# A change to a kernel

A Trainium2 kernel in raw Bass. Each change is traced through the code before it is run; then its result is given, and at the end why.

## The inputs

From the reference program:

~~~python
kernel_name = 'mk_flamingo_gated_d1_seqx_r4_c88f54'
~~~

The reference program's inputs, by name, type and shape:

~~~text
x: float32 [32, 112, 256]
ctx_1024: float32 [32, 375, 256]
g_xattn: float32 [1]
g_ffn: float32 [1]
L0_xattn_Wq: float32 [256, 256]
L0_xattn_bq: float32 [256]
L0_xattn_Wk: float32 [256, 256]
L0_xattn_bk: float32 [256]
L0_xattn_Wv: float32 [256, 256]
L0_xattn_bv: float32 [256]
L0_xattn_Wo: float32 [256, 256]
L0_xattn_bo: float32 [256]
L0_xattn_w1: float32 [64, 3]
L0_xattn_b1: float32 [64]
L0_xattn_w2: float32 [64, 64]
L0_xattn_b2: float32 [64]
L0_xattn_w3: float32 [1, 64]
L0_xattn_b3: float32 [1]
L0_ffn_w_gate: float32 [1024, 256]
L0_ffn_w_up: float32 [1024, 256]
L0_ffn_w_down: float32 [256, 1024]
~~~

## The kernel

This version passes the check below. Parts that the changes do not touch are left out, as marked.

~~~python
import math
from contextlib import ExitStack
import concourse.bass as bass
from concourse import mybir
F32 = mybir.dt.float32
BF16 = mybir.dt.bfloat16
ALU = mybir.AluOpType
ACT = mybir.ActivationFunctionType
AX = mybir.AxisListType
B, SQ, SK, D = 32, 112, 375, 256
H, DK = 16, 16
P = 128
C = D // P
# ... lines 14 to 22 left out
LOG_T_MIN, LOG_T_MAX = math.log(0.1), math.log(10.0)
EPS = 1e-5
ROUND = 1.5 * 2.0 ** 23
FLT_MAX = 3.4028234663852886e38
TWO_ONES = 1.0 + 0x3F80 / 2.0 ** 23
PARTS = 3
# ... lines 29 to 31 left out
SLOTS = 8
RING = 4
# ... lines 34 to 36 left out
SRING = 8
K_AHEAD = 2
Q_AHEAD = 2
V_LAG = 2
BACK = 26
O_LAG = 4
P_LAG = 5
# ... lines 44 to 49 stand in the diff
EARLY_GROUPS = EARLY_TILES // GROUP
TAILED = EARLY_GROUPS + 1
HRING, XRING, X_LAG, T_LAG, Y_LAG, YRING = 4, 8, 2, 3, 6, 4
# ... lines 53 to 55 left out
GROUPS = TILES // GROUP
TAIL = SLOTS * B + 2
def gated_block(nc, x_d, ctx_d, cst, out_d):
    qbounce = nc.dram_tensor("qbounce", (KRING, PARTS, DK * H, SQ), BF16).ap()
    x2_d = nc.dram_tensor("x2_dram", (B, SQ, D), F32).ap()
# ... lines 61 to 63 left out
    with es:
        def sb(name, shape, dt=F32):
            return es.enter_context(nc.sbuf_tensor(name, shape, dt))
# ... lines 67 to 70 left out
        wq, wk, wv, wo = (sb(f"w{n}_sb", [P, C, D]) for n in "qkvo")
        bq, bk = sb("bq_sb", [P, C]), sb("bk_sb", [P, C])
        bv, bo = sb("bv_sb", [P, D]), sb("bo_sb", [P, D])
        w1b = sb("w1b_sb", [P, 3, DH])
        w2t, w3b = sb("w2t_sb", [DH, DH]), sb("w3b_sb", [DH, P])
        b1, b2, b3 = sb("b1_sb", [DH, 1]), sb("b2_sb", [DH, 1]), sb("b3_sb", [P, 1])
# ... lines 77 to 88 stand in the diff
        qst = [sb(f"qst{i}", [MROW + PARTS, H, SQ], BF16) for i in range(KRING)]
        vas = sb("va", [P, VRING, KC, H, VW])
        va = [vas[:, i] for i in range(VRING)]
        sumk, sumq = sb("sumk", [P, SRING, C]), sb("sumq", [P, SRING, C])
        nm = sb("nm", [SQ, RING, H])
        nmp, nmr, nmt = sb("nmp", [SQ, PARTS, H], BF16), sb("nmr", [SQ, H]), sb("nmt", [PARTS * H, SQ], BF16)
        ex = sb("ex", [P, 4, SK])
        stats = sb("stats", [SQ, RING, H, 6])
# ... lines 97 to 107 stand in the diff
        LN_REST = LN_GROUPS[-1][1]
        PAIRS = (B - LN_REST) // 2
        x_in_pt = pt[0:SQ, :, :, :].rearrange("s a c q -> s (a c q)")
        passing = [x2[:, :, :], xt[0:SQ, :, :], xm[:, :, :]]
        def x_row(b):
            return x_in_pt[:, b * D:(b + 1) * D]
        FW = D * F // P
        gf, tgf, tgd = sb("gf_sb", [P, 1]), sb("tgf", [P, 1]), sb("tgd", [P, 1])
        raw_in_va = vas[:, :, :, :, :].rearrange("p i c h v -> p (i c h v)")
        wraw = [pt[:, :, :, :].rearrange("p a c q -> p (a c q)")[:, 0:FW], raw_in_va[:, 0:FW], raw_in_va[:, FW:2 * FW]]
# ... lines 118 to 124 stand in the diff
        hmax, hsc, hinv, ysc = sb("hmax", [P, TILES]), sb("hsc", [P, TILES]), sb("hinv", [P, TILES]), sb("ysc", [P, TILES])
        xl = ctxt[:, 2:4].rearrange("p i c k -> p (i c k)")[:, 0:2 * GROUP * D].rearrange("p (i g d) -> p i g d", i=2, g=GROUP)
        fxn = ex[:, :, :].rearrange("p a k -> p (a k)")[:, 0:2 * GROUP * D].rearrange("p (i g d) -> p i g d", i=2, g=GROUP)
        fxq = qp[:, :, :, :, :].rearrange("p i r c q -> p (i r c q)")[:, 0:2 * GROUP * D].rearrange("p (i g d) -> p i g d", i=2, g=GROUP)
        in_kp = kp[:, :, :, :, :].rearrange("p i c r k -> p (i c r k)")
        in_kf = kf.ap().bitcast(BF16).rearrange("p c k -> p (c k)")
        in_ctx = ctxt.ap().bitcast(BF16).rearrange("p i c k -> p i (c k)")[:, 4]
        room_at = [0]
        def roomy(ring, elements, bf16=False):
            first = room_at[0]
# ... lines 135 to 137 left out
            scale = 2 if bf16 else 1
# ... lines 139 to 160 left out
        p_m = ps("p_m", [P, 512])
        RIDE, RIDE_H, RIDE_G = SK, H // 4 * SQ, H // 4 * SQ + 2 * H
        ride = [p_s[i][:, :, RIDE:RIDE + SQ] for i in range(2)]
# ... lines 164 to 195 left out
        s_xn, s_xt, s_xtc = sem("s_xn"), sem("s_xt"), sem("s_xt_copied")
        s_kmm, s_kc, s_kx, s_kp2 = (sem(f"s_k_{i}") for i in ("projected", "copied", "split_chain", "split"))
        s_qmm, s_qc, s_qs, s_qx, s_qp2 = (sem(f"s_q_{i}") for i in ("projected", "copied", "summed", "split_chain", "split"))
# ... lines 199 to 201 left out
        s_qd = sem("s_q_in_dram")
# ... lines 203 to 205 left out
        s_h1, s_g1, s_h2, s_g2, s_h3, s_lt, s_ltx, s_c = (sem(f"s_mlp_{i}") for i in ("h1", "g1", "h2", "g2", "h3", "logt", "clip", "c"))
        s_st, s_e2, s_pv, s_oc = sem("s_scores_t"), sem("s_exp2"), sem("s_pv"), sem("s_o_copied")
        s_ob, s_rl, s_on, s_onx, s_ong = (sem(f"s_o_{i}") for i in ("back", "recip", "normed", "guard_chain", "guarded"))
# ... lines 209 to 217 left out
        s_ag, s_gx, s_gr, s_gq, s_gt, s_gc, s_gs = (sem(f"s_f_x_{i}") for i in ("means", "chain", "rounded", "quant", "transposed", "copied", "scales"))
# ... lines 219 to 235 left out
        FIRST_STACK, X2_AT = -10, -8
        REST_VAR, REST_SQRT, REST_RSTD = 6 * SLOTS + 6, 6 * SLOTS + 7, 7 * SLOTS + 1
        def ln_group(x):
            return next(i for i, (first, end) in enumerate(LN_GROUPS) if first <= x < end)
        def pair_at(t, lag):
            j, off = divmod(t - PAIR_AT - lag, 3)
            return j if off == 0 and 0 <= j < PAIRS else None
        def count(per_batch, n, extra=0):
            return per_batch * n + extra
        def ring_count(per_use, n, ring):
            return per_use * (n // ring + 1)
        ORDER = ["V2", "Q", "K0", "OP", "K1", "OB", "V0", "V1"]
        OF = {"Q": Q_AHEAD, "V0": -V_LAG, "V1": -V_LAG, "V2": -V_LAG - 1, "OP": -P_LAG, "K0": K_AHEAD, "K1": K_AHEAD, "OB": -O_LAG}
        FIRST, FIRST_KEYS = 2, {-16: (0, 0), -14: (0, 1), -12: (1, 0), -10: (1, 1)}
# ... lines 250 to 260 stand in the diff
            }[piece]
        def before(piece, n):
            at = ORDER.index(piece)
            while n >= -K_AHEAD:
# ... lines 265 to 267 left out
                if n >= -K_AHEAD and active(ORDER[at], n) and not (ORDER[at] in ("K0", "K1") and n + K_AHEAD < FIRST):
# ... lines 269 to 271 left out
            return 2 * t + i + 1
        def pair_of(n):
# ... lines 274 to 285 stand in the diff
        IDLE = {TILES: 2, TILES + 3: 1}
        LATE_AT = {10: TAILED, 13: TAILED + 1}
# ... lines 288 to 292 left out
        def group_at(t, lag):
            i, odd = divmod(t - X_AT - lag, 2)
# ... lines 295 to 304 left out
        def _(sp):
# ... lines 306 to 309 left out
            def load_w(dst, name, done):
                sp.dma_start(dst[:, :, :], cst[name].rearrange("(c p) o -> p c o", p=P)).then_inc(done, 16)
            def load_x(i):
                first, end = LN_GROUPS[i]
                sp.dma_start(x_in_pt[:, first * D:end * D].rearrange("s (b d) -> s b d", d=D), x_d[first:end].rearrange("b s d -> s b d")).then_inc(s_xs[i], 16)
# ... lines 315 to 326 left out
            def stack_first():
                for i, part in sorted(enumerate(K_STACK), key=lambda s: s[1]):
                    if i == part:
                        sp.wait_ge(*((s_kx, 1), (s_kx, 3), (s_kp2, 1))[part])
                    if i == 1:
                        bounce_q(0)
                    dst = kst[0][i * DK:(i + 1) * DK].rearrange("d (h c) k -> d h c k", c=C)[:, :, 0, 0:SK]
                    sp.dma_start(dst, kp[:, 0, 0, part, :]).then_inc(s_kst[0], 16)
            def stack_k(f, c):
                sp.wait_ge(s_kp2, count(2, f, c + 1))
                for i, part in enumerate(K_STACK):
# ... lines 338 to 346 stand in the diff
                for g in range(GROUP):
                    k = GROUP * i + g
                    sp.dma_start(xl[:, i % 2, g, :], x2_rows[P * k:P * (k + 1)]).then_inc(s_gl[i % 2], 16)
            def slot(t):
                n, p = divmod(t, SLOTS)
# ... lines 352 to 355 left out
                    load_ctx(n + 3)
                if p == 3 and 0 <= n - 1 < B:
# ... lines 358 to 366 stand in the diff
                    m = n - 4
                    if m >= 2:
# ... lines 369 to 371 left out
                    sp.dma_start(xm[:, m % 2, :], x_d[m]).then_inc(s_xm[m % 2], 16)
                if p == 5 and 0 <= n - P_LAG < B:
# ... lines 374 to 379 stand in the diff
                    if f >= KRING:
                        sp.wait_ge(s_st, count(2 * SLOTS, f - KRING, 2 * SLOTS))
# ... lines 382 to 384 left out
                if p == 7 and 0 <= f < B:
                    sp.wait_ge(s_qd, count(16, f, 16))
                    for row, first in ((0, 0), (3, 1), (5, 2)):
                        src = qbounce[f % KRING][first:PARTS].rearrange("r (d h) q -> (r d) (h q)", d=DK)
                        dst = qst[f % KRING][row * DK:(row + PARTS - first) * DK].rearrange("p h q -> p (h q)")
# ... lines 390 to 393 left out
                if 1 <= t - ROWS_AT + 1 < KRING:
                    if t == ROWS_AT:
                        sp.wait_ge(s_prp, PRP_ROWS)
                    sp.dma_start(kst[t - ROWS_AT + 1][MROW:MROW + PARTS], kst[0][MROW:MROW + PARTS]).then_inc(s_ones, 16)
# ... lines 398 to 433 left out
            for i in range(YRING):
                sp.wait_ge(s_out[i], 16 * (TILES // YRING))
        @block.gpsimd
        def _(pool):
            nc.gpsimd.memset(ones, 1.0).then_inc(s_prp, 1)
            pool.wait_ge(s_prp, PRP_ONES)
            nc.gpsimd.memset(stacks[0:MROW + PARTS, :, :, SK:SKP].rearrange("p i h k -> p (i h) k"), 0.0).then_inc(s_prp, 1)
            pool.wait_ge(s_prp, PRP_ONES + 1)
            nc.gpsimd.memset(room[MROW:MROW + PARTS, 0:H * SKP // 2], TWO_ONES).then_inc(s_prp, 1)
            pool.wait_ge(s_prp, PRP_ROWS)
            nc.gpsimd.memset(ln2[:, :], LN2).then_inc(s_prp, 1)
            pool.wait_ge(s_prp, PRP_LN2)
            def split_k(b, c):
# ... lines 447 to 451 left out
                hi, mid, lo = (kp[:, b % 2, c, i] for i in range(PARTS))
                done = count(6, b, 3 * c) if b == 0 else count(6, b, 3 * c - 3)
                nc.gpsimd.tensor_scalar(hi, kf[:, c], 1.0, 0.0, ALU.mult, ALU.add).then_inc(s_kx, 1)
                pool.wait_ge(s_kx, done + 1)
                nc.gpsimd.tensor_tensor(kf[:, c], kf[:, c], hi, ALU.subtract).then_inc(s_kx, 1)
                pool.wait_ge(s_kx, done + 2)
# ... lines 458 to 477 stand in the diff
                m, m5 = n - O_LAG, n - P_LAG
                if p == 0 and 0 <= n - 1 < B:
# ... lines 480 to 484 left out
                    nc.gpsimd.tensor_scalar(nmp[:, 0], src, 1.0, 0.0, ALU.mult, ALU.add).then_inc(s_mpx, 1)
                    pool.wait_ge(s_mpx, count(3, b, 1))
                    nc.gpsimd.tensor_tensor(nmr[:, :], src, nmp[:, 0], ALU.subtract).then_inc(s_mpx, 1)
                    pool.wait_ge(s_mpx, count(3, b, 2))
                    nc.gpsimd.tensor_scalar(nmp[:, 1], nmr[:, :], 1.0, 0.0, ALU.mult, ALU.add).then_inc(s_mpx, 1)
                    pool.wait_ge(s_mpx, count(3, b, 3))
                    nc.gpsimd.tensor_tensor(nmp[:, 2], nmr[:, :], nmp[:, 1], ALU.subtract).then_inc(s_mp, 1)
                if p == 1 and pair_of(n - 1):
                    j = (n - 1) // 2
# ... lines 494 to 500 stand in the diff
                    if m5 == 0:
                        pool.wait_ge(s_smallw, TGBO)
                    else:
# ... lines 504 to 511 stand in the diff
                    me, ve, mo, vo = sv[:, :, 1], sv[:, :, 2], sv[:, :, 4], sv[:, :, 5]
                    def upto(i):
# ... lines 514 to 519 left out
                    nc.gpsimd.tensor_scalar(fe[:, :], me, even / odd, 0.0, ALU.mult, ALU.add).then_inc(s_fx, 1)
                    nc.gpsimd.tensor_tensor(fb[:, :], me, mo, ALU.subtract).then_inc(s_fx, 1)
                    upto(1)
                    nc.gpsimd.tensor_tensor(fa[:, :], fe[:, :], mo, ALU.add).then_inc(s_fx, 1)
                    upto(3)
                    nc.gpsimd.tensor_scalar(fe[:, :], fb[:, :], even * odd / SK, 0.0, ALU.mult, ALU.add).then_inc(s_fx, 1)
                    nc.gpsimd.tensor_tensor(fc[:, :], ve, vo, ALU.add).then_inc(s_fx, 1)
                    nc.gpsimd.tensor_tensor(prod[:, :, :], sumq[:, t0:t0 + 2, :], sumk[:, t0:t0 + 2, :], ALU.mult).then_inc(s_fx, 1)
                    upto(4)
                    nc.gpsimd.tensor_tensor(fe[:, :], fe[:, :], fb[:, :], ALU.mult).then_inc(s_fx, 1)
                    upto(6)
                    nc.gpsimd.tensor_tensor(prodm[:, :, :, :], prod[:, :, :].unsqueeze(2).to_broadcast([P, 2, HG, C]),
                                            hmask[:, :].unsqueeze(1).unsqueeze(3).to_broadcast([P, 2, HG, C]), ALU.mult).then_inc(s_fx, 1)
                    upto(7)
                    nc.gpsimd.tensor_tensor(fc[:, :], fc[:, :], fe[:, :], ALU.add).then_inc(s_fx, 1)
                if p == 4 and pair_of(n):
                    j = n // 2
                    pool.wait_ge(s_fr, j)
                    nc.gpsimd.tensor_tensor(fd[:, :], fa[:, :], fa[:, :], ALU.mult).then_inc(s_feat, 1)
# ... lines 539 to 546 stand in the diff
                        pool.wait_ge(s_xa[x % 2], ring_count(16, x - HOMED, 2))
                    nc.gpsimd.tensor_scalar(xn[:, :], xa[:, x % 2, :] if x >= HOMED else x_row(x), mv[:, x, 0:1], rstd[:, x:x + 1], ALU.subtract, ALU.mult).then_inc(s_xn, 1)
                if p == 4 and 0 <= n + K_AHEAD < B:
# ... lines 550 to 561 stand in the diff
                    nc.gpsimd.tensor_scalar(bo[:, :], bo[:, :], tg[:, 0:1], 0.0, ALU.mult, ALU.add).then_inc(s_smallw, 1)
                    for j, s in enumerate((1.0 / (SQ * SK), -1.0 / SQ, 1.0 / (SQ * (SK - 1.0) * (SK // 2) ** 2))):
                        nc.gpsimd.tensor_scalar(w1b[:, j], w1b[:, j], s, 0.0, ALU.mult, ALU.add).then_inc(s_smallw, 1)
                for h in range(2):
                    if t == SCALE_AT[0][h]:
                        pool.wait_ge(s_tn, TN_SCALE)
                        nc.gpsimd.tensor_scalar(wraw[0][:, in_half(h)], wraw[0][:, in_half(h)], wscale[:, 0:1], ROUND, ALU.mult, ALU.add).then_inc(s_sc0, 1)
                if t == UNCLIPPED_AT[2][1]:
                    pool.wait_ge(s_scl, 4)
                    nc.gpsimd.tensor_scalar(wq8[2][:, in_half(1)], wraw[2][:, in_half(1)], 1.0, -ROUND, ALU.mult, ALU.add).then_inc(s_raw2, 1)
# ... lines 572 to 587 left out
            def quant_group(i):
                pool.wait_ge(s_gr, count(1, i, 1))
                if i == 0:
                    pool.wait_ge(s_qd, 16 * B)
                if i >= 2:
                    pool.wait_ge(s_gt, count(1, i - 2, 1))
                nc.gpsimd.tensor_scalar(fxq[:, i % 2], fxn[:, i % 2], 1.0, -ROUND, ALU.mult, ALU.add).then_inc(s_gq, 1)
            def tile(s):
                n = s - 2
                if 0 <= n < TILES:
                    j = step_of(n)
                    if n == in_step(j)[0]:
                        first, end = n, n + len(in_step(j))
# ... lines 601 to 603 left out
                        nc.gpsimd.tensor_scalar(ysc[:, first:end], hsc[:, first:end], tgd[:, 0:1], 0.0, ALU.mult, ALU.add).then_inc(s_ysc, 1)
# ... lines 605 to 608 left out
                    nc.gpsimd.tensor_scalar(hq[n % HRING][:, half], hr[n % HRING][:, half], 1.0, -ROUND, ALU.mult, ALU.add).then_inc(s_hq, 1)
                n = s - Y_LAG - 1
                if 0 <= n < TILES - ON_DVE:
# ... lines 612 to 615 left out
                    nc.gpsimd.tensor_tensor(yo[n % YRING], ty[n % 2], xr[n % XRING], ALU.add).then_inc(s_yo, 1)
# ... lines 617 to 620 left out
        def _(dve):
            steps = [0]
            def chain(ins, done, at):
                steps[0] += 1
                ins.then_inc(done, 1)
                dve.wait_ge(done, at)
            def ln_stats(i):
                first, end = LN_GROUPS[i]
# ... lines 629 to 634 left out
                chain(last, s_ln, count(4, i, 2))
                chain(nc.vector.tensor_scalar(vpe[0:SQ, first:end], mv[:, first:end, 1], EPS, None, ALU.add), s_ln, count(4, i, 3))
            def ln_rstd(i):
                first, end = LN_GROUPS[i]
                dve.wait_ge(s_lnq, i + 1)
                chain(nc.vector.reciprocal(rstd[:, first:end], sdev[0:SQ, first:end]), s_ln, count(4, i, 4))
            ln_stats(0)
            ln_rstd(0)
            nc.vector.tensor_scalar(xn[:, :], x_row(0), mv[:, 0, 0:1], rstd[:, 0:1], ALU.subtract, ALU.mult).then_inc(s_xn, 1)
            dve.wait_ge(s_wq, 32)
# ... lines 645 to 656 stand in the diff
                chain(nc.vector.tensor_copy(hi, kf[:, 1]), s_kd, 1)
                chain(nc.vector.tensor_tensor(kf[:, 1], kf[:, 1], hi, ALU.subtract), s_kd, 2)
                chain(nc.vector.tensor_copy(mid, kf[:, 1]), s_kd, 3)
                dve.wait_ge(s_kp2, 1)
                nc.vector.tensor_tensor(lo, kf[:, 1], mid, ALU.subtract).then_inc(s_kp2, 1)
            def setup(t):
# ... lines 663 to 667 left out
                if t == -14:
# ... lines 669 to 672 left out
                    nc.vector.tensor_scalar(xn[:, :], x_row(1), mv[:, 1, 0:1], rstd[:, 1:2], ALU.subtract, ALU.mult).then_inc(s_xn, 1)
# ... lines 674 to 690 left out
                if t == REST_VAR:
                    dve.wait_ge(s_pag, PAIRS)
                    nc.vector.tensor_scalar(vpe[0:SQ, LN_REST:B], mv[:, LN_REST:B, 1], EPS, None, ALU.add).then_inc(s_ln, 1)
                if t == REST_RSTD:
                    dve.wait_ge(s_lnq, len(LN_GROUPS) + 1)
                    nc.vector.reciprocal(rstd[:, LN_REST:B], sdev[0:SQ, LN_REST:B]).then_inc(s_ln, 1)
            def slot(t):
                n, p = divmod(t, SLOTS)
                m, m5 = n - O_LAG, n - P_LAG
                def copy_v(b, ch):
# ... lines 701 to 705 left out
                    nc.vector.tensor_tensor(va[b % VRING][0:KEYS[ch], ch, :, 0:DK], p_m[0:KEYS[ch], 0:D].rearrange("k (h d) -> k h d", d=DK),
                                            bv[0:KEYS[ch], :].rearrange("k (h d) -> k h d", d=DK), ALU.add).then_inc(s_vc, 1)
                if p in V_COPY_AT:
                    ch, lag = V_COPY_AT[p]
                    if roomy_row(n - 1) and p in (0, 1):
                        if p == 0:
# ... lines 712 to 726 stand in the diff
                    if m5 >= 2:
                        dve.wait_ge(s_x2d[m5 % 2], ring_count(16, m5 - 2, 2))
                    nc.vector.scalar_tensor_tensor(out=x2[:, m5 % 2, :], in0=p_m[0:SQ, 0:D], scalar=tg[0:SQ, 0:1], in1=xm[:, m5 % 2, :],
                                                   op0=ALU.mult, op1=ALU.add).then_inc(s_x2, 1)
                if p == 6 and 0 <= m < B:
                    ob = p_m[0:SQ, 0:H * VW].rearrange("q (h v) -> q h v", v=VW)
                    dve.wait_ge(s_ob, count(1, m, 1))
                    nc.vector.reciprocal(rl[:, :], ob[:, :, DK]).then_inc(s_rl, 1)
                    dve.wait_ge(s_rl, count(1, m, 1))
                    if m > 0:
                        dve.wait_ge(s_ong, count(1, m))
                    nc.vector.tensor_tensor(on[:, :].rearrange("q (h d) -> q h d", d=DK), ob[:, :, 0:DK],
                                            rl[:, :].unsqueeze(2).to_broadcast([SQ, H, DK]), ALU.mult).then_inc(s_on, 1)
# ... lines 740 to 754 left out
                        dve.wait_ge(s_op, count(1, m5))
                    nc.vector.tensor_copy(ot[:, :, :], ride_of(t, m5)).then_inc(s_otc, 1)
# ... lines 757 to 765 stand in the diff
                now = [k for k in range(TILES) if t == stat_slot(need(k))]
                for k in now:
                    dve.wait_ge(s_xl2[k % 2], ring_count(16, k, 2))
                    nc.vector.bn_stats(st2[:, k, :], xt[:, k % 2, :]).then_inc(s_bn2, 1)
                if p == 7 and roomy_row(n):
                    copy_v(n - V_LAG, 1)
                for k in now:
                    dve.wait_ge(s_bn2, k + 1)
                    nc.vector.bn_aggr(mv2[:, k], st2[:, k]).then_inc(s_ag, 1)
                setup(t)
                if t == TOT_AT:
                    dve.wait_ge(s_tot, 1)
                    nc.vector.tensor_scalar(wtot[:, :], p_t[0][:, 0:3], 1.0 / (D * F), None, ALU.mult).then_inc(s_tn, 1)
# ... lines 779 to 783 left out
                    nc.vector.tensor_tensor(tgd[:, :], tgf[:, :], wtot[:, 2:3], ALU.mult).then_inc(s_tn, 1)
# ... lines 785 to 794 left out
            def rows_var(first, end, j):
                dve.wait_ge(s_ag, end)
                nc.vector.tensor_scalar(vpe2[:, first:end], mv2[:, first:end, 1], EPS, None, ALU.add).then_inc(s_ln2, 1)
            def rows_scale(first, end, j):
                dve.wait_ge(s_sq2, j + 1)
                nc.vector.reciprocal(rstd2[:, first:end], sdev2[:, first:end]).then_inc(s_ln2, 1)
                dve.wait_ge(s_ln2, count(3, j, 2))
                dve.wait_ge(s_gx, count(4, end // GROUP))
                nc.vector.tensor_tensor(rstd2[:, first:end], rstd2[:, first:end], xsc[:, first:end], ALU.mult).then_inc(s_ln2, 1)
                dve.wait_ge(s_ln2, count(3, j, 3))
                nc.vector.tensor_scalar(gsc[:, first:end], rstd2[:, first:end], wtot[:, 0:1], None, ALU.mult).then_inc(s_gs, 1)
                nc.vector.tensor_scalar(usc[:, first:end], rstd2[:, first:end], wtot[:, 1:2], None, ALU.mult).then_inc(s_gs, 1)
            def x_group(i):
                of = slice(GROUP * i, GROUP * (i + 1))
# ... lines 809 to 827 left out
                nc.vector.tensor_reduce(xmax[:, of], fxn[:, i % 2], axis=AX.X, op=ALU.max, apply_absolute_value=True).then_inc(s_gx, 1)
                dve.wait_ge(s_gx, count(4, i, 2))
                nc.vector.tensor_scalar(xsc[:, of], xmax[:, of], XSC_MIN, 1.0 / 127.0, ALU.max, ALU.mult).then_inc(s_gx, 1)
# ... lines 831 to 846 left out
            def tile(s):
# ... lines 848 to 854 left out
                if 0 <= n < TILES:
# ... lines 856 to 865 left out
                    if n == in_step(j)[-1]:
                        first, end = in_step(j)[0], n + 1
# ... lines 868 to 891 left out
        def _(act):
# ... lines 893 to 913 left out
            def slot(t):
# ... lines 915 to 935 left out
                for i, name in enumerate(("wgt", "wut", "wdt")):
                    if t == WRAW_AT[i]:
                        if i == 0:
                            act.wait_ge(s_xn, HOMED)
                            act.wait_ge(s_ln, LN_DONE - 3)
                        act.dma_start(wraw[i], cst[name].rearrange("(c p) o -> p c o", p=P)).then_inc(s_wl[i], 16)
                def copy_k():
# ... lines 943 to 948 left out
                    nc.scalar.activation(kf[:, c], k_home(f, c)[:, 0:SK], ACT.Identity, bias=bk[:, c:c + 1],
                                         accum_out=sumk[:, f % SRING, c:c + 1]).then_inc(s_kc, 1)
# ... lines 951 to 957 left out
                if p == 7 and pair_of(n):
# ... lines 959 to 961 left out
                    nc.scalar.activation(hid2[:, :], t_h2, ACT.Gelu, bias=b2[:, 0:1]).then_inc(s_g2, 1)
# ... lines 963 to 968 left out
                if p == 0 and pair_of(n - 1):
                    act.wait_ge(s_h3, (n - 1) // 2)
                    if n > 3:
                        act.wait_ge(s_ltx, (n - 1) // 2 - 1)
                    nc.scalar.activation(lt[:, :], t_h3, ACT.Identity, bias=b3[:, 0:1]).then_inc(s_lt, 1)
                if p == 2 and pair_of(n - 1):
                    if n == 3:
# ... lines 976 to 982 stand in the diff
                    if b > 0:
                        act.wait_ge(s_mrow, count(16, b))
# ... lines 985 to 991 left out
                if 0 <= r < SLOTS * B:
# ... lines 993 to 995 left out
                    for i in range(2):
                        h = 2 * pr + i
                        act.wait_ge(s_st, count(2 * SLOTS, nr, h + 1))
                        if h == 0 and nr % 2 == 0:
                            act.wait_ge(s_c, nr // 2 + 1)
                        if r == 0 and i == 0:
                            act.wait_ge(s_raw, 5)
                        nc.scalar.activation(pt[:, (2 * r + i) % 8], st_home(r, i)[:, 0:KC * SQ].rearrange("k (c q) -> k c q", c=KC), ACT.Exp,
                                             scale=ct[:, nr % RING, h:h + 1]).then_inc(s_e2, 1)
                if 0 <= t - 1 < SLOTS * B:
# ... lines 1006 to 1009 left out
                    for i in range(2):
                        h = 2 * pe_ + i
                        nc.scalar.activation(ex[0:SQ, 2 * ((t - 1) % 2) + i, :], p_s[(t - 1) % 2][0:SQ, i, 0:SK], ACT.Exp,
                                             bias=nm[:, ne % RING, h:h + 1]).then_inc(s_e1, 1)
                if copying and 0 < t < BACK:
                    copy_k()
                for i in (1, 2, 0):
                    for h in range(2):
# ... lines 1018 to 1021 left out
                        if t == SCALE_AT[i][h] and i > 0:
                            act.wait_ge(s_tn, TN_SCALE)
                            nc.scalar.activation(wraw[i][:, half], wraw[i][:, half], ACT.Copy, scale=wscale[:, i:i + 1], bias=ROUND).then_inc(s_scl, 1)
                        if t == UNCLIPPED_AT[i][h] and (i, h) != (2, 1):
# ... lines 1026 to 1030 left out
                            nc.scalar.activation(wq8[i][:, half], wraw[i][:, half], ACT.Copy, bias=-ROUND).then_inc(s_raw, 1)
                if p == 6 and pair_of(n):
# ... lines 1033 to 1037 left out
                    nc.scalar.activation(hid1[:, :], t_h1, ACT.Gelu, bias=b1[:, 0:1]).then_inc(s_g1, 1)
# ... lines 1039 to 1076 left out
        def _(pe):
# ... lines 1078 to 1094 left out
            def slot(t):
                n, p = divmod(t, SLOTS)
                m, m5, f = n - O_LAG, n - P_LAG, n + K_AHEAD
                mm = nc.tensor.matmul
# ... lines 1099 to 1180 left out
                        pe.wait_ge(s_oc, min(n - O_LAG, B))
                    pe.wait_ge(s_mp, count(1, n - 1, 1))
                    nc.tensor.transpose(t_m, nmp[:, :, :].rearrange("q r h -> q (r h)"), identb[0:SQ, 0:SQ]).then_inc(s_mt, 1)
# ... lines 1184 to 1197 stand in the diff
                    if v == 0 and ch == 0:
                        pe.wait_ge(s_w, 16 * WEIGHTS)
                    for k in range(C):
                        last = mm(p_m[0:KEYS[ch], 0:D], ctxt[:, v % CRING, k, ch * KR:ch * KR + KEYS[ch]], wv[:, k, :], start=(k == 0), stop=(k == C - 1))
                    last.then_inc(s_vmm, 1)
                if p in V_AT and active(f"V{V_AT[p][0]}", n) and not (p == 0 and roomy_row(n - 1)):
                    value(V_AT[p][0], n - V_AT[p][1], n)
                if p == 3 and active("OP", n):
# ... lines 1206 to 1226 left out
                if p == 5 and pair_of(n):
# ... lines 1228 to 1235 left out
                    r0 = (n - 2) % RING
                    mm(t_h1, w1b[:, 0], prodm[:, :, :, :].rearrange("p b h c -> p (b h c)"), start=True, stop=False)
                    mm(t_h1, w1b[0:SQ, 1], nm[:, r0:r0 + 2].rearrange("q b h -> q (b h)"), start=False, stop=False)
                    mm(t_h1, w1b[0:SQ, 2], fd[:, :], start=False, stop=True).then_inc(s_h1, 1)
# ... lines 1240 to 1243 left out
                if p == 7 and pair_of(n):
# ... lines 1245 to 1247 left out
                    mm(t_h3, w3b[:, :], hid2[:, :], start=True, stop=True).then_inc(s_h3, 1)
                if 0 <= r < SLOTS * B and t < TAIL:
                    scores_t()
                if t == TOT_AT:
# ... lines 1252 to 1254 left out
                    mm(p_t[0][:, 0:3], ones, wsum[:, 1, :], start=False, stop=True).then_inc(s_tot, 1)
# ... lines 1256 to 1316 left out
def kernel(x, ctx_1024, g_xattn, g_ffn, L0_xattn_Wq, L0_xattn_bq, L0_xattn_Wk, L0_xattn_bk, L0_xattn_Wv, L0_xattn_bv,
# ... lines 1318 to 1322 left out
    def rows(a, n=P):
# ... lines 1324 to 1331 left out
        "bq": by_tile(L0_xattn_bq).reshape(C, P).T, "bk": by_tile(L0_xattn_bk).reshape(C, P).T,
# ... lines 1333 to 1347 left out
~~~

## The check

Each version is built for the chip and then run in the instruction-level simulator with its race detector on. The run must end, and the outputs must be finite and agree with the reference within bounds. A version can fail by a data race, a semaphore race, a deadlock, NaN or inf, wrong values, a read of memory that it has not written, or a refusal by the build. The simulator fills memory that was never written with NaN and refuses most reads of bytes that still belong to an earlier tile.

## Change 1, to the kernel above

~~~diff
--- before.py
+++ after.py
@@ -44,6 +44,7 @@
 LN_GROUPS = [(0, 1), (1, 4), (4, 10)]
 HOMED = 4
 LN2 = math.log(2.0)
+SINGLES = 3
 TILES = B * SQ // P
 GROUP = 2
 EARLY_TILES = 22
@@ -77,12 +78,13 @@
         gx, tg, ln2 = sb("gx_sb", [P, 1]), sb("tg_sb", [P, 1]), sb("ln2_sb", [P, 1])
         ident, identb = sb("ident_sb", [P, P]), sb("identb_sb", [P, P], BF16)
         hmask = sb("hmask_sb", [P, HG])
-        st1, mv = sb("st1", [SQ, B, 6]), sb("mv", [SQ, B, 2])
+        stw, mv = sb("st1", [P, B, 6]), sb("mv", [SQ, B, 2])
+        st1 = stw[0:SQ]
         rstd, vpe, sdev = sb("rstd", [SQ, B]), sb("vpe", [P, B]), sb("sdev", [P, B])
         ctxt = sb("ctxt", [P, CRING, C, SK])
-        xn, xnt = sb("xn", [SQ, D]), sb("xnt", [P, C, SQ])
+        xn, xnt = sb("xn", [SQ, D]), sb("xnt", [P, 2, C, SQ])
         kp, qp = sb("kp", [P, 2, C, PARTS, SK], BF16), sb("qp", [P, 2, PARTS, C, SQ], BF16)
-        kf, qf = sb("kf", [P, C, SK]), sb("qf", [P, C, SQ])
+        kf, qf = sb("kf", [P, C, SK]), sb("qf", [P, 2, C, SQ])
         room = sb("kst", [P, KRING * H * SKP // 2])
         stacks = room.ap().bitcast(BF16).rearrange("p (i h k) -> p i h k", i=KRING, h=H)
         kst = [stacks[0:MROW + PARTS, i] for i in range(KRING)]
@@ -97,11 +99,11 @@
         fa, fb, fc, fd, fe = (sb(f"f{i}", [SQ, 2 * H]) for i in "abcde")
         prod, prodm = sb("prod", [P, 2, C]), sb("prodm", [P, 2, HG, C])
         hid1, hid2 = sb("hid1", [DH, 2 * H]), sb("hid2", [DH, 2 * H])
-        lt, ltc = sb("lt", [P, 2 * H]), sb("ltc", [P, 2 * H])
+        lt = sb("lt", [P, 2 * H])
         ct = sb("ct", [P, RING, H])
         pt = sb("pt", [P, 8, KC, SQ])
         oa = sb("oa", [P, H // 4, SQ])
-        rl, on, onn, ong = sb("rl", [SQ, H]), sb("on", [SQ, D]), sb("onn", [SQ, D]), sb("ong", [SQ, D])
+        rl, on, ong = sb("rl", [SQ, H]), sb("on", [SQ, D]), sb("ong", [SQ, D])
         ot = sb("ot", [P, C, SQ])
         xa, xm, x2 = sb("xa", [SQ, 2, D]), sb("xm", [SQ, 2, D]), sb("x2", [SQ, 2, D])
         xt = sb("xt", [P, 2, D])
@@ -118,7 +120,7 @@
         wq8 = [sb(f"wq8_{i}", [P, FW], BF16) for i in range(3)]
         ones = oa[:, :, :].rearrange("p g q -> p (g q)")[:, 0:P]
         wsum, wtot, wscale = sb("wsum", [P, 2, 3]), sb("wtot", [P, 3]), sb("wscale", [P, 3])
-        st2, mv2 = sb("st2", [P, TILES, 6]), sb("mv2", [P, TILES, 2])
+        st2, mv2 = stw[:, 0:TILES], sb("mv2", [P, TILES, 2])
         rstd2, vpe2, sdev2 = sb("rstd2", [P, TILES]), vpe, sdev
         xmax, xsc, xinv = sb("xmax", [P, TILES]), sb("xsc", [P, TILES]), sb("xinv", [P, TILES])
         gsc, usc = sb("gsc", [P, TILES]), sb("usc", [P, TILES])
@@ -250,11 +252,17 @@
         def k_home(f, c):
             return p_t[c] if f < FIRST else p_m
         def active(piece, n):
-            return 0 <= n + OF[piece] < B
+            return 0 <= n + OF[piece] < B and (piece != "Q" or n <= 0 or n % 2 == 1 or n + Q_AHEAD == LN_REST)
+        def projected(n):
+            first = n + Q_AHEAD
+            pair = n > 0 and first + 1 < B and LN_REST not in (first, first + 1)
+            return range(first, first + (2 if pair else 1)) if active("Q", n) else range(0)
+        def event(f):
+            return f if f < SINGLES else SINGLES + (f - SINGLES) // 2 + (f >= LN_REST)
         def emptied(piece, n):
             b = n + OF[piece]
             return {
-                "Q": (s_qc, count(1, b, 1)),
+                "Q": (s_qc, count(1, event(b), 1)),
                 "V0": (s_vc, count(3, b, 1)), "V1": (s_vc, count(3, b, 2)), "V2": (s_vc, count(3, b, 3)),
                 "K0": (s_kc, count(2, b, 1)), "K1": (s_kc, count(2, b, 2)),
                 "OB": (s_on, count(1, b, 1)), "OP": (s_x2, count(1, b, 1)),
@@ -274,12 +282,14 @@
             return n % 2 == 0 and 2 <= n <= B
         def roomy_row(n):
             return pair_of(n) and n < B
-        def queries_at(n):
-            return 0 if roomy_row(n - 1) else 1
         def turned(t):
             n, p = divmod(t, SLOTS)
-            x = n + 1 + Q_AHEAD if p == 7 and pair_of(n) else n + Q_AHEAD if p == 0 and not pair_of(n - 1) else B
+            x = n + Q_AHEAD if p == 0 and (n <= 0 or n + Q_AHEAD == LN_REST) else n + 3 if n >= 0 and p == (7 if n % 2 == 0 else 0) and n + 3 != LN_REST else B
             return x if 0 <= x < B else None
+        def normed(t):
+            n, p = divmod(t, SLOTS)
+            x = 2 if t == X2_AT else n + 3 if p == 5 else n + 4 if p == 7 and n + 4 != LN_REST else B
+            return x if t == X2_AT or n >= 0 and (n % 2 == 0 or x == LN_REST) and x < B else None
         BETWEEN = {SLOTS * (B + 3) + 4: 0, SLOTS * (B + 3) + 6: 1, SLOTS * (B + 3) + 7: 2, SLOTS * (B + 4) + 1: 3, SLOTS * (B + 4) + 2: 4, SLOTS * (B + 4) + 5: 5, SLOTS * (B + 5) + 4: 6, SLOTS * (B + 6) + 4: 7}
         X_AT, SQ_AT = TAIL, 9
         VAR_AT, SQRT_AT, RSTD_AT, RSTD_LATE = SLOTS * B + 6, SLOTS * B + 7, SLOTS * (B + 3) + 2, 18
@@ -338,9 +348,9 @@
                     dst = kst[f % KRING][i * DK:(i + 1) * DK].rearrange("d (h c) k -> d h c k", c=C)[:, :, c, 0:SK]
                     sp.dma_start(dst, kp[:, f % 2, c, part, :]).then_inc(s_kst[f % KRING], 16)
             def bounce_q(f):
-                sp.wait_ge(s_qp2, count(1, f, 1))
+                sp.wait_ge(s_qp2, count(1, event(f), 1))
                 sp.dma_start(qbounce[f % KRING].rearrange("r (p c) q -> p r (c q)", c=C),
-                             qp[:, f % 2].rearrange("p r c q -> p r (c q)")).then_inc(s_qd, 16)
+                             qp[:, (f + 1) % 2].rearrange("p r c q -> p r (c q)")).then_inc(s_qd, 16)
             def load_group(i):
                 if i >= 2:
                     sp.wait_ge(s_gx, count(4, i - 2, 1))
@@ -358,9 +368,9 @@
                     b = n - 1
                     sp.wait_ge(s_mtc, count(1, b, 1))
                     sp.dma_start(qst[b % KRING][MROW:MROW + PARTS], nmt[:, :]).then_inc(s_mrow, 16)
-                if p == 4 and 0 < f < B:
+                if p == 4 and 0 < f < B and n <= 0:
                     bounce_q(f)
-                if p == 5 and HOMED <= n + 4 < B:
+                if p == (1 if n % 2 == 0 else 5) and HOMED <= n + 4 < B:
                     sp.wait_ge(s_xn, count(1, n + 4 - 2, 1))
                     load_xa(n + 4)
                 if p == 5 and 0 <= n - 4 < B:
@@ -374,6 +384,8 @@
                     m5 = n - P_LAG
                     sp.wait_ge(s_x2, count(1, m5, 1))
                     sp.dma_start(x2_d[m5], x2[:, m5 % 2, :]).then_inc(s_x2d[m5 % 2], 16)
+                if p == 5 and 0 < f < B and n > 0:
+                    bounce_q(f)
                 if t == FIRST_STACK:
                     stack_first()
                 if p == 6 and 0 < f < B:
@@ -458,20 +470,22 @@
                 nc.gpsimd.tensor_scalar(mid, kf[:, c], 1.0, 0.0, ALU.mult, ALU.add).then_inc(s_kx, 1)
                 pool.wait_ge(s_kx, done + 3)
                 nc.gpsimd.tensor_tensor(lo, kf[:, c], mid, ALU.subtract).then_inc(s_kp2, 1)
-            def split_q(b):
-                pool.wait_ge(s_qc, count(1, b, 1))
-                if b >= 2:
-                    pool.wait_ge(s_qd, count(16, b - 2, 16))
-                lo, mid, hi = (qp[:, b % 2, i] for i in range(PARTS))
-                done = count(3, b)
-                nc.gpsimd.tensor_scalar(hi, qf[:, :, :], 1.0, 0.0, ALU.mult, ALU.add).then_inc(s_qx, 1)
+            def split_q(rows):
+                first, e = rows[0], event(rows[0])
+                pool.wait_ge(s_qc, count(1, e, 1))
+                if first >= 2:
+                    pool.wait_ge(s_qd, count(16, first - 3 + len(rows), 16))
+                of = slice((first + 1) % 2, (first + 1) % 2 + len(rows))
+                lo, mid, hi = (qp[:, of, i] for i in range(PARTS))
+                done = count(3, e)
+                nc.gpsimd.tensor_scalar(hi, qf[:, of], 1.0, 0.0, ALU.mult, ALU.add).then_inc(s_qx, 1)
                 pool.wait_ge(s_qx, done + 1)
-                pool.wait_ge(s_qs, count(1, b, 1))
-                nc.gpsimd.tensor_tensor(qf[:, :, :], qf[:, :, :], hi, ALU.subtract).then_inc(s_qx, 1)
+                pool.wait_ge(s_qs, count(1, e, 1))
+                nc.gpsimd.tensor_tensor(qf[:, of], qf[:, of], hi, ALU.subtract).then_inc(s_qx, 1)
                 pool.wait_ge(s_qx, done + 2)
-                nc.gpsimd.tensor_scalar(mid, qf[:, :, :], 1.0, 0.0, ALU.mult, ALU.add).then_inc(s_qx, 1)
+                nc.gpsimd.tensor_scalar(mid, qf[:, of], 1.0, 0.0, ALU.mult, ALU.add).then_inc(s_qx, 1)
                 pool.wait_ge(s_qx, done + 3)
-                nc.gpsimd.tensor_tensor(lo, qf[:, :, :], mid, ALU.subtract).then_inc(s_qp2, 1)
+                nc.gpsimd.tensor_tensor(lo, qf[:, of], mid, ALU.subtract).then_inc(s_qp2, 1)
             odd, even = float(SK // 2), float(SK - SK // 2)
             def slot(t):
                 n, p = divmod(t, SLOTS)
@@ -494,7 +508,7 @@
                     pool.wait_ge(s_lt, j)
                     if j > 1:
                         pool.wait_ge(s_c, j - 1)
-                    nc.gpsimd.tensor_scalar(ltc[:, :], lt[:, :], LOG_T_MIN, LOG_T_MAX, ALU.max, ALU.min).then_inc(s_ltx, 1)
+                    nc.gpsimd.tensor_scalar(lt[:, :], lt[:, :], LOG_T_MIN, LOG_T_MAX, ALU.max, ALU.min).then_inc(s_ltx, 1)
                 if p == 6 and 0 < n + K_AHEAD < B:
                     split_k(n + K_AHEAD, 1)
                 if p == 1 and 0 <= m5 < B:
@@ -504,8 +518,8 @@
                         pool.wait_ge(s_x2, count(1, m5))
                     pool.wait_ge(s_xm[m5 % 2], ring_count(16, m5, 2))
                     nc.gpsimd.tensor_tensor(xm[:, m5 % 2, :], xm[:, m5 % 2, :], bo[0:SQ, :], ALU.add).then_inc(s_xb, 1)
-                if p == 3 and 0 < n + Q_AHEAD < B:
-                    split_q(n + Q_AHEAD)
+                if p == 3 and n + Q_AHEAD > 0 and projected(n):
+                    split_q(projected(n))
                 if p == 2 and pair_of(n):
                     j, r0, t0 = n // 2, (n - 2) % RING, (n - 2) % SRING
                     sv = stats[:, r0:r0 + 2].rearrange("q b h s -> q (b h) s")
@@ -539,8 +553,8 @@
                     pool.wait_ge(s_feat, 2 * j - 1)
                     pool.wait_ge(s_fx, 9 * j)
                     nc.gpsimd.tensor_tensor(fd[:, :], fd[:, :], fc[:, :], ALU.mult).then_inc(s_feat, 1)
-                if (p == 5 and n >= 0 or t == X2_AT) and 1 < n + 3 < B:
-                    x = n + 3
+                x = normed(t)
+                if x is not None:
                     pool.wait_ge(s_ln, LN_ALL if x >= LN_REST else 4 * ln_group(x) + 4)
                     pool.wait_ge(s_xt, count(1, x))
                     if x >= HOMED:
@@ -550,12 +564,12 @@
                     split_k(n + K_AHEAD, 0)
                 if p == 7 and 0 <= m < B:
                     pool.wait_ge(s_on, count(1, m, 1))
-                    nc.gpsimd.tensor_scalar(onn[:, :], on[:, :], 0.0, -FLT_MAX, ALU.min, ALU.max).then_inc(s_onx, 1)
-                    nc.gpsimd.tensor_scalar(on[:, :], on[:, :], FLT_MAX, 0.0, ALU.min, ALU.max).then_inc(s_onx, 1)
                     if m > 0:
                         pool.wait_ge(s_ott, count(1, m))
+                    nc.gpsimd.tensor_scalar(ong[:, :], on[:, :], 0.0, -FLT_MAX, ALU.min, ALU.max).then_inc(s_onx, 1)
+                    nc.gpsimd.tensor_scalar(on[:, :], on[:, :], FLT_MAX, 0.0, ALU.min, ALU.max).then_inc(s_onx, 1)
                     pool.wait_ge(s_onx, count(2, m, 2))
-                    nc.gpsimd.tensor_tensor(ong[:, :], onn[:, :], on[:, :], ALU.add).then_inc(s_ong, 1)
+                    nc.gpsimd.tensor_tensor(ong[:, :], ong[:, :], on[:, :], ALU.add).then_inc(s_ong, 1)
                 if t == 13:
                     pool.wait_ge(s_w, 16 * WEIGHTS)
                     pool.wait_ge(s_pra, 1)
@@ -645,12 +659,12 @@
             chain(nc.vector.tensor_scalar(wq[:, :, :], wq[:, :, :], 0.25, None, ALU.mult), s_pre, 1)
             chain(nc.vector.tensor_scalar(bq[:, :], bq[:, :], 0.25, None, ALU.mult), s_pre, WQ)
             def split_first_q():
-                lo, mid, hi = (qp[:, 0, i] for i in range(PARTS))
-                chain(nc.vector.tensor_copy(hi, qf[:, :, :]), s_qx, 1)
+                lo, mid, hi = (qp[:, 1, i] for i in range(PARTS))
+                chain(nc.vector.tensor_copy(hi, qf[:, 1]), s_qx, 1)
                 dve.wait_ge(s_qs, 1)
-                chain(nc.vector.tensor_tensor(qf[:, :, :], qf[:, :, :], hi, ALU.subtract), s_qx, 2)
-                chain(nc.vector.tensor_copy(mid, qf[:, :, :]), s_qx, 3)
-                nc.vector.tensor_tensor(lo, qf[:, :, :], mid, ALU.subtract).then_inc(s_qp2, 1)
+                chain(nc.vector.tensor_tensor(qf[:, 1], qf[:, 1], hi, ALU.subtract), s_qx, 2)
+                chain(nc.vector.tensor_copy(mid, qf[:, 1]), s_qx, 3)
+                nc.vector.tensor_tensor(lo, qf[:, 1], mid, ALU.subtract).then_inc(s_qp2, 1)
             def split_first_k():
                 hi, mid, lo = (kp[:, 0, 1, i] for i in range(PARTS))
                 dve.wait_ge(s_kc, 2)
@@ -712,15 +726,24 @@
                             copy_v(n - lag, 2)
                     elif 0 <= n - lag < B:
                         copy_v(n - lag, ch)
-                if p == queries_at(n) + 1 and 0 <= n + Q_AHEAD < B:
-                    b = n + Q_AHEAD
-                    dve.wait_ge(s_qmm, count(1, b, 1))
-                    if b > 0:
-                        dve.wait_ge(s_qp2, count(1, b))
-                    nc.vector.tensor_tensor(qf[:, :, :], p_m[:, 0:C * SQ].rearrange("p (c q) -> p c q", c=C),
-                                            bq[:, :].unsqueeze(2).to_broadcast([P, C, SQ]), ALU.add).then_inc(s_qc, 1)
-                    dve.wait_ge(s_qc, count(1, b, 1))
-                    nc.vector.tensor_reduce(sumq[:, b % SRING, :], qf[:, :, :], axis=AX.X, op=ALU.add).then_inc(s_qs, 1)
+                rows = projected(n)
+                if p == 2 and rows:
+                    first, e, of = rows[0], event(rows[0]), slice((rows[0] + 1) % 2, (rows[0] + 1) % 2 + len(rows))
+                    dve.wait_ge(s_qmm, count(1, e, 1))
+                    if e > 0:
+                        dve.wait_ge(s_qp2, count(1, e))
+                    nc.vector.tensor_tensor(qf[:, of].rearrange("p j c q -> p c j q"),
+                                            p_m[:, 0:C * len(rows) * SQ].rearrange("p (c j q) -> p c j q", c=C, q=SQ),
+                                            bq[:, :].unsqueeze(2).unsqueeze(3).to_broadcast([P, C, len(rows), SQ]), ALU.add).then_inc(s_qc, 1)
+                if p == (3 if n > 0 else 2) and rows:
+                    first, e, j = rows[0], event(rows[0]), (rows[0] + 1) % 2
+                    dve.wait_ge(s_qc, count(1, e, 1))
+                    if len(rows) == 2 and first % SRING < SRING - 1:
+                        nc.vector.tensor_reduce(sumq[:, first % SRING:first % SRING + 2, :], qf[:, :], axis=AX.X, op=ALU.add).then_inc(s_qs, 1)
+                    else:
+                        for i, f in enumerate(rows):
+                            last = nc.vector.tensor_reduce(sumq[:, f % SRING, :], qf[:, j + i], axis=AX.X, op=ALU.add)
+                        last.then_inc(s_qs, 1)
                 if p == 4 and 0 <= m5 < B:
                     dve.wait_ge(s_op, count(1, m5, 1))
                     dve.wait_ge(s_xb, count(1, m5, 1))
@@ -757,9 +780,9 @@
                 x = turned(t)
                 if x is not None:
                     dve.wait_ge(s_xt, count(1, x, 1))
-                    if x > 0:
-                        dve.wait_ge(s_qmm, count(1, x))
-                    nc.vector.tensor_copy(xnt[:, :, :], ride[t % 2]).then_inc(s_xtc, 1)
+                    if x > 1:
+                        dve.wait_ge(s_qmm, count(1, event(x - 2), 1))
+                    nc.vector.tensor_copy(xnt[:, (x + 1) % 2], ride[t % 2]).then_inc(s_xtc, 1)
                 if 0 <= t < SLOTS * B:
                     nc.vector.tensor_reduce(nm[:, n % RING, 2 * p:2 * p + 2], p_s[t % 2][0:SQ, :, 0:SK], axis=AX.X, op=ALU.max,
                                             negate=True).then_inc(s_max, 1)
@@ -976,7 +999,7 @@
                         act.wait_ge(s_prp, PRP_LN2)
                     act.wait_ge(s_ltx, (n - 1) // 2)
                     r0 = (n - 3) % RING
-                    nc.scalar.activation(ct[:, r0:r0 + 2].rearrange("p b h -> p (b h)"), ltc[:, :], ACT.Exp, scale=-1.0, bias=ln2[:, 0:1]).then_inc(s_c, 1)
+                    nc.scalar.activation(ct[:, r0:r0 + 2].rearrange("p b h -> p (b h)"), lt[:, :], ACT.Exp, scale=-1.0, bias=ln2[:, 0:1]).then_inc(s_c, 1)
                 if p == 2 and 0 <= n - 1 < B:
                     b = n - 1
                     act.wait_ge(s_mt, count(1, b, 1))
@@ -1184,14 +1207,16 @@
                 if p == 7 and pair_of(n):
                     pe.wait_ge(s_g1, n // 2)
                     mm(t_h2, w2t[:, :], hid1[:, :], start=True, stop=True).then_inc(s_h2, 1)
-                if p == queries_at(n) and active("Q", n):
+                rows = projected(n)
+                if p == 1 and rows:
                     take("Q", n)
                     if n + Q_AHEAD == 0:
                         pe.wait_ge(s_pre, WQ)
-                    pe.wait_ge(s_xtc, count(1, n + Q_AHEAD, 1))
+                    pe.wait_ge(s_xtc, count(1, rows[-1], 1))
+                    of, wide = slice((rows[0] + 1) % 2, (rows[0] + 1) % 2 + len(rows)), len(rows) * SQ
                     for c in range(C):
                         for k in range(C):
-                            last = mm(p_m[:, c * SQ:(c + 1) * SQ], wq[:, k, c * P:(c + 1) * P], xnt[:, k, :], start=(k == 0), stop=(k == C - 1))
+                            last = mm(p_m[:, c * wide:(c + 1) * wide], wq[:, k, c * P:(c + 1) * P], xnt[:, of, k, :], start=(k == 0), stop=(k == C - 1))
                     last.then_inc(s_qmm, 1)
                 def value(ch, v, row):
                     take(f"V{ch}", row)
~~~

### Trace

1. The hunks in order.
- `SINGLES = 3` is new.
- `stw` [P,B,6] backs both `st1` and `st2`. `xnt` and `qf` gain a two-row dimension.
- `ltc` and `onn` go.
- `active`, `projected`, `event` and `emptied` change, so s_qmm, s_qc, s_qs and s_qp2 count events instead of rows.
- `queries_at` goes; `turned` changes and `normed` is new.
- SP: `bounce_q` takes its count from the new functions, moves to p 5 for n > 0, and `load_xa` moves to p 1 on even n.
- Pool: `split_q(rows)`, in-place clip of `lt`, normalisation by `normed(t)`, guard through `ong`.
- DVE: first split, query copy, sums into `sumq`, `xnt` copy.
- ACT: `ct` from `lt`.
- PE: projection at p 1 into up to 448 columns of `p_m`.

2. Coverage of `projected`, with LN_REST = 10. n = -2, -1, 0 give rows 0, 1, 2. n = 1, 3, 5 give (3,4), (5,6), (7,8). n = 7: 10 is in (9,10), so 9 alone. n = 8 gives 10. n = 9 gives (11,12), n = 27 gives (29,30), n = 29 gives 31 alone. Every row appears once. `event`: 0, 1, 2, 3, 4, 5, then 9→6, 10→7, (11,12)→8, (29,30)→17, 31→18. The sequence has no gap or repeat, so each `count(1, e, 1)` fits its producer.

3. Are the halves consistent? Row f uses (f+1)%2: row 0 in 1, row 1 in 0, row 3 in 0, row 4 in 1, row 31 in 0. Every pair starts odd, so its slice is 0:2. `split_first_q` uses `qf[:, 1]` and `qp[:, 1]`, and `bounce_q(0)` reads `qp[:, 1]`. These agree.

4. Transposes. `turned`: t=-16→0, -8→1, 0→2, 7→3, 8→4, 23→5, 24→6, 39→7, 40→8, 55→9; t=56 is excluded since 7+3 = 10; 64→10, 71→11, 72→12, and t=231→31. `normed`: -8→2, 5→3, 7→4, 21→5, 23→6, 53→9, 61→10, 69→11, 71→12, 229→31. Each row is normalised before it is turned. Row 10 waits for LN_ALL, whose reciprocal stands at REST_RSTD = 57, before 61.

5. Can `xn` be overwritten early? Pool waits `s_xt, count(1, x)`, the transpose of row x-1. Row 4 at t=7 needs the transpose of row 3 in PE slot 7, which needs Pool slot 5. PE slot 8 then needs Pool slot 7. The chain moves forward only. Row 4 also waits s_ln at 12. That group's slot is in left-out setup lines, and the row formerly needed it at t=13; nothing printed puts it after t=7.

6. Input rows. `load_xa(4)` at t=1 waits s_xn 3, reached at -8. `load_xa(6)` at t=17 waits 5, from t=7. `load_xa(10)` at t=49 waits 9, row 8 at t=39. `load_xa(12)` at t=65 waits 11, row 10 at t=61. `load_xa(31)` at t=221 waits 30, row 29 at t=213. Each frees the right half of `xa` and precedes its reader.

7. `xnt` reuse: `dve.wait_ge(s_qmm, count(1, event(x - 2), 1))`. x=4 waits 3 (row 2's event), x=5 waits 4, x=11 waits 7, x=12 waits 8. These are the last readers of the same half. PE waits `s_xtc, count(1, rows[-1], 1)`: 5 for (3,4) in slot 9, after the copy in slot 8. No loop.

8. Does the pair fit PSUM, and do layouts agree? The output is 2·2·112 = 448 fp32, under the 512 that the Trainium skill gives for one bank. PE writes column c·224 + j·112 + q, and DVE reads `(c j q)`. The moving operand has [2,112] free elements against 224 output columns: counts agree, and 224 is legal. DVE patterns have three free dimensions, which the skill's `s3s3d3_tt` holds. Only one input is PSUM.

9. `p_m` order. PE takes Q at p 1, DVE empties it at p 2; even rows already ran so. The moved odd rows are later than before, after V2 and before K0 in ORDER. On even rows without Q, `active` is false and the neighbour's emptying is used. When active, `emptied` gives event(first)+1, matching s_qc.

10. `qf` and `qp` reuse. DVE waits `s_qp2, count(1, e)`, the previous event's split. Pool waits s_qd at 16·(first-2+len): pair (3,4) 48, row 9 128, row 10 144, (11,12) 176, row 31 480. Each covers the last bounce from the halves written; for the pair (11,12), row 10 is bounced at n=8 p 5 and awaited by SP at p 7. Could DMA increments mix? SP waits for s_qd of f at p 7 before the next row's bounce, so only completed transfers count.

11. `sumq`. Pair 3 writes slots 3:5. Pair (7,8) has 7%8 = 7 and writes 7 and 0 separately; only the last increments. The skill calls the VectorE queue strict FIFO, so the last completion stands for both reads. Slot 0 was read by Pool at n=2 p 2, ahead of the split of (5,6) at n=3, whose s_qp2 DVE awaits at n=5. For the feature read at even n, Pool's own split has already waited for rows n-2 and n-1. Whether a left-out line there also waits on s_qs is not visible.

12. In-place `lt`. Pool waits s_lt j, then clips; ACT reads after s_ltx j. ACT's next write of `lt` waits for the earlier clip and for s_h3; that product comes behind s_g2, an ACT increment later than ACT's own read of `lt`, so the read is covered too. No stale or early value.

13. Guard. `ong` is overwritten by the first operation, so the s_ott wait must precede it, and it was moved there. `on` is clipped in place after its read, with no wait between the two, as in the version before. The s_onx wait at 2 covers both operands of the add. Core-to-core reads do not arise, since each partition keeps its core.

14. Aliased statistics. `st1` rows 10..31 are aggregated before the DVE wait `s_pag, PAIRS` at t=54. Does an `st2` write precede it? Tile 0 needs x2 of row 1, produced at n=6 p 4, t=52, then stored and reloaded. At worst tile 0 touches `stw[:, 0]`, last used by row 0 much earlier; tile 10 comes far later. Both sides are DVE, and DVE has itself waited for the earlier uses: by the `chain` on s_ln for rows 0..9 and by `s_pag, PAIRS` for rows 10..31. Closed.

15. Riding columns. t=7 and 8 take different halves of `p_s`. DVE copies the ride before its max of the same slot, and that max gates reuse. Odd n from 3 to 27 at p 0, except n=7, is a new riding slot. The slot of the output transposes is in left-out lines; no conflict is printed.

16. Space: +896 for `xnt`, +896 for `qf`, -128, -1024, -672: net -32 bytes per partition. It fits.

17. Weighing: no printed line gives a fault. The riskiest new access is the pair split into both halves of `qp`, closed by `pool.wait_ge(s_qd, count(16, first - 3 + len(rows), 16))`. The remaining doubt is a left-out wait that still counts rows, the slot of the third normalisation group, or a rider at odd p 0. The forecast is a pass.

Verdict before the run: it passes the check (chance of passing: 73 in 100).

### Result

The version passed the check. It also gave the right result on a Trainium2 chip.

## Why change 1 passed

A near version deadlocked:

~~~text
DeadlockException: Deadlock detected!
simulate(): machine quiescent with 7 timeline(s) still parked — deadlock:
  Core 0: PL waits for DVE, DVE waits for PE, PE waits for PL.
  Core 0: PL is stuck at I-1765 (EventSemaphore, just before kernel.py:561): s_ln_dve (Sem128) is 13 and must be >= 14. DVE I-4072 (Reciprocal, kernel.py:709) would add 1, but comes 6 instructions after I-4062, where DVE is stuck.
  Core 0: DVE is stuck at I-4062 (EventSemaphore, just before kernel.py:784): s_scores (Sem159) is 56 and must be >= 57. PE I-10707 (Matmult, kernel.py:1152) would add 1, but comes 5 instructions after I-10701, where PE is stuck; 199 more instructions would add to it.
[cut]
~~~

From that version to this one:

~~~diff
--- before.py
+++ after.py
@@ -253,10 +253,11 @@
             return p_t[c] if f < FIRST else p_m
         def active(piece, n):
-            return 0 <= n + OF[piece] < B and (piece != "Q" or n <= 0 or n % 2 == 1)
+            return 0 <= n + OF[piece] < B and (piece != "Q" or n <= 0 or n % 2 == 1 or n + Q_AHEAD == LN_REST)
         def projected(n):
             first = n + Q_AHEAD
-            return range(first, min(first + (1 if n <= 0 else 2), B)) if active("Q", n) else range(0)
+            pair = n > 0 and first + 1 < B and LN_REST not in (first, first + 1)
+            return range(first, first + (2 if pair else 1)) if active("Q", n) else range(0)
         def event(f):
-            return f if f < SINGLES else SINGLES + (f - SINGLES) // 2
+            return f if f < SINGLES else SINGLES + (f - SINGLES) // 2 + (f >= LN_REST)
         def emptied(piece, n):
             b = n + OF[piece]
@@ -284,10 +285,10 @@
         def turned(t):
             n, p = divmod(t, SLOTS)
-            x = n + Q_AHEAD if p == 0 and n <= 0 else n + 3 if n >= 0 and p == (7 if n % 2 == 0 else 0) else B
+            x = n + Q_AHEAD if p == 0 and (n <= 0 or n + Q_AHEAD == LN_REST) else n + 3 if n >= 0 and p == (7 if n % 2 == 0 else 0) and n + 3 != LN_REST else B
             return x if 0 <= x < B else None
         def normed(t):
             n, p = divmod(t, SLOTS)
-            x = 2 if t == X2_AT else n + 3 if p == 5 else n + 4 if p == 7 else B
-            return x if t == X2_AT or n >= 0 and n % 2 == 0 and x < B else None
+            x = 2 if t == X2_AT else n + 3 if p == 5 else n + 4 if p == 7 and n + 4 != LN_REST else B
+            return x if t == X2_AT or n >= 0 and (n % 2 == 0 or x == LN_REST) and x < B else None
         BETWEEN = {SLOTS * (B + 3) + 4: 0, SLOTS * (B + 3) + 6: 1, SLOTS * (B + 3) + 7: 2, SLOTS * (B + 4) + 1: 3, SLOTS * (B + 4) + 2: 4, SLOTS * (B + 4) + 5: 5, SLOTS * (B + 5) + 4: 6, SLOTS * (B + 6) + 4: 7}
         X_AT, SQ_AT = TAIL, 9
~~~

Pool obeys its waits in program order, so a wait for a later DVE slot can close a loop. Row 10 (`LN_REST`) is the first whose normalisation waits `LN_ALL`. The three groups give `s_ln` 12, `REST_VAR` at t=54 gives 13 and the reciprocal at `REST_RSTD = 7 * SLOTS + 1` = 57 gives 14.

The near version's `n + 4 if p == 7` put row 10 on Pool at n=6, t=55. The message shows Pool stuck with `s_ln_dve` at 13, needing 14 from DVE I-4072, and DVE stuck at I-4062 for `s_scores` 57, likely the scores of slot 56. PE, which would supply them, waits for Pool; the Pool product it needs is not printed.

Here `n + 4 != LN_REST` drops t=55, and `x == LN_REST` admits n=7, p=5, t=61, after 57. `turned` moves row 10 from 56 to 64. `LN_REST not in (first, first + 1)` projects 9 and 10 alone, and `(f >= LN_REST)` counts the extra event, so the semaphores still match. The rule comes from the code's slot order and the message.

The trace in hindsight. The forecast was right. Step 4 decided it: "whose reciprocal stands at REST_RSTD = 57, before 61", with t=56 excluded from the transposes. Steps 2, 7 and 10 close the event counts that row 10's own projection changes. Step 17 ranks the `qp` halves as riskiest, while the near run failed at row 10's normalisation. Step 5 (third group's slot), step 11 (a possible `s_qs` wait), step 14 (which engine aggregates the pairs) and step 15 (other riders) rested on left-out lines. The pass settles the doubts named in step 17 for this version: no wait left counting rows, group slot or rider broke the check.

To carry over. When work on an in-order engine is moved to an earlier slot, compare the new slot with the slot of every producer it waits for, above all at the first row that switches to a later semaphore value such as `LN_ALL`. If one item is then taken out of a pairing, recount the event numbers for every item after it.
